# A change to a kernel

A Trainium2 kernel in raw Bass. Each change is traced through the code before it is run; then its result is given, and at the end why.

## The inputs

From the reference program:

~~~python
kernel_name = 'mk_xattn_ffn_d1_seqx_r8_a1cd44'
~~~

The reference program's inputs, by name, type and shape:

~~~text
x: float32 [8, 128, 128]
ctx_2048: float32 [8, 120, 256]
mask_BxS2_if0: int32 [8, 120]
L0_xattn_W_in: float32 [128, 128]
L0_xattn_b_in: float32 [128]
L0_xattn_g_res: float32 [128]
L0_xattn_g_init: float32 [256]
L0_ffn_Wr: float32 [8, 128]
L0_ffn_Wg: float32 [8, 512, 128]
L0_ffn_Wu: float32 [8, 512, 128]
L0_ffn_Wd: float32 [8, 128, 512]
~~~

## The kernel

This version passes the check below. Parts that the changes do not touch are left out, as marked.

~~~python
from contextlib import ExitStack
import numpy as np
import concourse.bass as bass
from concourse import mybir
ALU = mybir.AluOpType
ACT = mybir.ActivationFunctionType
F32 = mybir.dt.float32
F32R = mybir.dt.float32r
BF16 = mybir.dt.bfloat16
I32 = mybir.dt.int32
AX_X = mybir.AxisListType.X
P = 128
B = 8
S = 128
D = 128
CW = 256
PL = 120
E = 8
F = 512
FC = F // P
HALVES = 2
HB = B // HALVES
HT = HB * S
UNITS = HALVES * FC
RING = 4
AHEAD = UNITS
LEAD = 2
HID = 2
LN_EPS = 1e-5
RMS_EPS = 1e-5
F32_EPS = float(np.finfo(np.float32).eps)
LOW = -3.0e38
C_DECAY, C_DESC, C_ALL = 0, D, D + E
def build(nc, x, ctx_in, mask_t, consts, w_in_t, b_in, g_res, g_init, w_router_t, w_experts, out_t):
    with ExitStack() as stack:
        def sb(name, shape, dt=F32):
            return stack.enter_context(nc.sbuf_tensor(name, shape, dt))
        def psum(name):
            return stack.enter_context(nc.psum_tensor(name, [P, 512], F32))
        def sem(name):
            return stack.enter_context(nc.semaphore(name))
        ps_g = [psum(f"ps_g{i}") for i in range(2)]
        ps_u = [psum(f"ps_u{i}") for i in range(2)]
        ps_x = [psum(f"ps_x{i}") for i in range(2)]
        ps_out = [psum(f"ps_out{i}") for i in range(2)]
        x_sb = sb("x_sb", [P, B, D])
        x_t = sb("x_t", [P, B * S])
        ctx_sb = sb("ctx_sb", [PL, B, CW])
        ctx_sq = sb("ctx_sq", [PL, B, CW])
        patch = sb("patch", [PL, B, D])
        ctx_ss = sb("ctx_ss", [PL, B])
        ctx_ms = sb("ctx_ms", [PL, B])
        ctx_rms = sb("ctx_rms", [PL, B])
        con = sb("con", [P, C_ALL])
        ones = sb("ones", [P, P])
        ident = sb("ident", [P, P])
# ... lines 57 to 62 left out
        seq_rows = sb("seq_rows", [B, B, PL], BF16)
        seq_cols = sb("seq_cols", [PL, B, B], BF16)
        expert_rows = sb("expert_rows", [2 * E, E, P])
        row_pick = sb("row_pick", [2 * E, 2, P], F32R)
        w_in_sb = sb("w_in_sb", [P, D])
        w_in_g = sb("w_in_g", [P, D])
        w_in_c = sb("w_in_c", [P, D])
        g_res_sb = sb("g_res_sb", [P, 1])
        b_in_sb = sb("b_in_sb", [1, D])
        g_init_sb = sb("g_init_sb", [P, D])
        w_router = sb("w_router", [P, E])
        half_neg = sb("half_neg", [P, 8])
        mask_i = sb("mask_i", [PL, B], I32)
        mask_f = sb("mask_f", [PL, B])
# ... lines 77 to 79 left out
        bound = sb("bound", [B, S])
        plug = sb("plug", [B, S])
        plug_b = sb("plug_b", [B, S], BF16)
        pick = sb("pick", [PL, B * S])
        mix = sb("mix", [PL, B, S])
        stats = sb("stats", [P, 2, B, 6])
        mv = sb("mv", [P, 2, B, 2])
        var_e = sb("var_e", [P, 2, B])
        rstd = sb("rstd", [P, 2, B])
        x_h = sb("x_h", [P, B, D])
        x1 = sb("x1", [P, B, D])
        xr = sb("xr", [P, B, D])
        xr_t = sb("xr_t", [P, B * S])
        xr_hi = sb("xr_hi", [P, B * S], F32R)
        xr_lo = sb("xr_lo", [P, B * S], F32R)
# ... lines 95 to 101 left out
        both = sb("both", [P, B, E])
# ... lines 103 to 125 left out
        y_sb = sb("y_sb", [P, B * S])
        decay = con[0:PL, C_DECAY:C_DECAY + PL]
# ... lines 128 to 130 left out
        con_in = sem("con_in")
        mask_in = sem("mask_in")
        win_in = sem("win_in")
        router_in = sem("router_in")
        bias_in = sem("bias_in")
        ginit_in = sem("ginit_in")
# ... lines 137 to 140 left out
        pool_step = sem("pool_step")
        ident_ready = sem("ident_ready")
        tri_ready = sem("tri_ready")
        iota_ready = sem("iota_ready")
        seq_ready = sem("seq_ready")
        win_ready = sem("win_ready")
        winc_ps = sem("winc_ps")
        winc_ready = sem("winc_ready")
        ss_ready = sem("ss_ready")
        rms_ready = sem("rms_ready")
        patch_ready = sem("patch_ready")
        maskf_ready = sem("maskf_ready")
# ... lines 153 to 157 left out
        pick_ready = sem("pick_ready")
        mix_ps = sem("mix_ps")
# ... lines 160 to 167 left out
        x1_ready = sem("x1_ready")
# ... lines 169 to 171 left out
        xrhi_ready = sem("xrhi_ready")
        xrlo_ready = sem("xrlo_ready")
# ... lines 174 to 181 left out
        rowpick_ready = sem("rowpick_ready")
# ... lines 183 to 195 left out
        hidlo_done = sem("hidlo_done")
        down_done = sem("down_done")
        out_done = sem("out_done")
        y_ready = sem("y_ready")
        def cols(h):
            return slice(h * HT, (h + 1) * HT)
        def seqs(h):
            return slice(h * HB, (h + 1) * HB)
        def loads(e, s):
            return 8 * (e - s) + 16
        block = stack.enter_context(nc.Block())
        @block.sync
        def _(sp):
            xv = x.rearrange("b s d -> s b d")
            cv = ctx_in.rearrange("b p c -> p b c")
            sp.dma_start(mask_i[:], mask_t).then_inc(mask_in, 16)
            sp.dma_start(x_sb[:, seqs(0), :], xv[:, seqs(0), :]).then_inc(x_in[0], 16)
            sp.dma_start(ctx_sb[:, seqs(0), :], cv[:, seqs(0), :]).then_inc(ctx_half[0], 16)
            sp.dma_start(x_sb[:, seqs(1), :], xv[:, seqs(1), :]).then_inc(x_in[1], 16)
            sp.dma_start(ctx_sb[:, seqs(1), :], cv[:, seqs(1), :]).then_inc(ctx_half[1], 16)
            sp.dma_start(con[:], consts).then_inc(con_in, 16)
            sp.dma_start(w_router[:], w_router_t).then_inc(router_in, 16)
            for s in range(2):
                sp.dma_start(wg_raw[:, s, :], w_experts[s, :, 0:F]).then_inc(wg_loaded[s], 16)
                sp.dma_start(wud_raw[:, s, :], w_experts[s, :, F:3 * F]).then_inc(wud_loaded[s], 16)
            with sp.Fori(0, E // 2 - 1) as i:
                e = i * 2
                for s in range(2):
                    nxt = w_experts[bass.ds(e + s + 2, 1)].rearrange("a p n -> (a p) n")
                    sp.wait_ge(wghi_ready, e + s + 1)
                    sp.wait_ge(wglo_ready, e + s + 1)
                    sp.dma_start(wg_raw[:, s, :], nxt[:, 0:F]).then_inc(wg_loaded[s], 16)
                    sp.wait_ge(wudhi_ready, e + s + 1)
                    sp.wait_ge(wudlo_ready, e + s + 1)
                    sp.dma_start(wud_raw[:, s, :], nxt[:, F:3 * F]).then_inc(wud_loaded[s], 16)
            for h in range(HALVES):
                sp.wait_ge(y_ready, h + 1)
                sp.dma_start(out_t[h], y_sb[:, cols(h)]).then_inc(stored, 16)
            sp.wait_ge(stored, 16 * HALVES)
        @block.gpsimd
        def _(pool):
            steps = [0]
            def chain(ins):
                steps[0] += 1
                ins.then_inc(pool_step, 1)
                pool.wait_ge(pool_step, steps[0])
            nc.gpsimd.memset(half_neg[:], -0.5)
            nc.gpsimd.memset(ones[:], 1.0)
            nc.gpsimd.memset(seq_cols[:], 0.0)
            nc.gpsimd.memset(seq_rows[:], 0.0)
            chain(nc.gpsimd.memset(expert_rows[:], 0.0))
            nc.gpsimd.affine_select(out=tri[:], in_=ones[0:PL, 0:PL], compare_op=ALU.is_ge, fill=0.0, base=0,
                                    pattern=[[1, PL]], channel_multiplier=-1).then_inc(tri_ready, 1)
            nc.gpsimd.affine_select(out=ident[:], in_=ones[:], compare_op=ALU.is_equal, fill=0.0, base=0,
                                    pattern=[[-1, P]], channel_multiplier=1).then_inc(ident_ready, 1)
            nc.gpsimd.iota(t1_i[:], pattern=[[1, S]], base=1, channel_multiplier=0)
            nc.gpsimd.iota(p1_i[:], pattern=[[0, 1]], base=1, channel_multiplier=1).then_inc(iota_ready, 1)
            nc.gpsimd.memset(seq_cols[:].rearrange("p b m -> p (b m)")[:, 0:B * B:B + 1], 1.0)
            nc.gpsimd.affine_select(out=seq_rows[:], in_=seq_rows[:], compare_op=ALU.not_equal, fill=1.0, base=0,
                                    pattern=[[-1, B], [0, PL]], channel_multiplier=1).then_inc(seq_ready, 1)
            pool.wait_ge(ident_ready, 1)
            nc.gpsimd.tensor_scalar(centre[:], ident[:], 1.0, -1.0 / D, ALU.mult, ALU.add)
            pool.wait_ge(win_in, 32)
            nc.gpsimd.tensor_tensor(w_in_g[:], w_in_sb[:], g_res_sb[:].to_broadcast([P, D]), ALU.mult
                                    ).then_inc(win_ready, 1)
            def power(stage, h):
                pool.wait_ge(var_ready, HALVES * stage + h + 1)
                nc.gpsimd.tensor_tensor(rstd[:, stage, seqs(h)], var_e[:, stage, seqs(h)],
                                        half_neg[:, 0:HB], ALU.pow).then_inc(rstd_ready, 1)
            power(0, 0)
            chain(nc.gpsimd.affine_select(out=expert_rows[:], in_=expert_rows[:], compare_op=ALU.not_equal, fill=1.0,
                                          base=0, pattern=[[-1, E], [0, P]], channel_multiplier=1))
            chain(nc.gpsimd.affine_select(out=expert_rows[:], in_=expert_rows[:], compare_op=ALU.not_equal, fill=1.0,
                                          base=-E, pattern=[[-1, E], [0, P]], channel_multiplier=1))
            nc.gpsimd.tensor_copy(row_pick[:, 0, :], expert_rows[:, 0, :]).then_inc(rowpick_ready, 1)
            power(0, 1)
            pool.wait_ge(ginit_in, 16)
            for h in range(HALVES):
                pool.wait_ge(ctx_half[h], 16)
                nc.gpsimd.tensor_tensor(patch[:, seqs(h), :], ctx_sb[:, seqs(h), 0:D],
                                        g_init_sb[0:PL, :].rearrange("p (a d) -> p a d", a=1
                                                                     ).to_broadcast([PL, HB, D]),
                                        ALU.mult).then_inc(patch_ready, 1)
            pool.wait_ge(ss_ready, B)
            chain(nc.gpsimd.tensor_scalar(ctx_ms[:], ctx_ss[:], 1.0 / CW, RMS_EPS, ALU.mult, ALU.add))
            nc.gpsimd.tensor_tensor(ctx_rms[:], ctx_ms[:], half_neg[0:PL, 0:B], ALU.pow).then_inc(rms_ready, 1)
            def low_gate(e, s):
                pool.wait_ge(wghi_ready, e + 1)
                nc.gpsimd.tensor_tensor(wg_lo[:, s, :], wg_raw[:, s, :], wg_hi[:, s, :].bitcast(F32), ALU.subtract
                                        ).then_inc(wglo_ready, 1)
            def low_updown(e, s):
                pool.wait_ge(wudhi_ready, e + 1)
                nc.gpsimd.tensor_tensor(wud_lo[:, s, :], wud_raw[:, s, :], wud_hi[:, s, :].bitcast(F32), ALU.subtract
                                        ).then_inc(wudlo_ready, 1)
            def low_scaled(e, s, h):
                pool.wait_ge(xshi_ready, HALVES * e + h + 1)
                nc.gpsimd.tensor_tensor(xs_lo[:, s, cols(h)], xs[:, s, cols(h)], xs_hi[:, s, cols(h)].bitcast(F32),
                                        ALU.subtract).then_inc(xslo_ready, 1)
            def expert(e, s, last):
                t = 1 - s
                if not (last and s == 1):
                    rows = expert_rows[:, e + 1, :] if isinstance(e, int) else \
                        expert_rows[:, bass.ds(e + 1, 1), :].rearrange("k a p -> k (a p)")
                    if not isinstance(e, int) or e > 0:
                        pool.wait_ge(spread_ps, HALVES * e)
                    nc.gpsimd.tensor_copy(row_pick[:, t, :], rows).then_inc(rowpick_ready, 1)
                    low_updown(e + 1, t)
                    low_scaled(e + 1, t, 0)
                    low_scaled(e + 1, t, 1)
                if not last:
                    low_gate(e + 2, s)
# ... lines 307 to 319 left out
        def _(act):
            act.dma_start(w_in_sb[:], w_in_t).then_inc(win_in, 16)
            act.dma_start(g_res_sb[:], g_res).then_inc(win_in, 16)
            act.dma_start(b_in_sb[:], b_in).then_inc(bias_in, 16)
            act.dma_start(g_init_sb[:], g_init.to_broadcast([P, D])).then_inc(ginit_in, 16)
            def squares(h):
                act.wait_ge(ctx_half[h], 16)
                for b in range(h * HB, (h + 1) * HB):
                    nc.scalar.activation(ctx_sq[:, b, :], ctx_sb[:, b, :], ACT.Square, accum_out=ctx_ss[:, b:b + 1]
                                         ).then_inc(ss_ready, 1)
            def copy_xt(h):
                act.wait_ge(xt_ps, h + 1)
                nc.scalar.activation(x_t[:, cols(h)], ps_x[h][:], ACT.Copy).then_inc(xt_ready, 1)
            copy_xt(0)
            act.wait_ge(winc_ps, 1)
            nc.scalar.activation(w_in_c[:], ps_out[1][:, 0:D], ACT.Copy).then_inc(winc_ready, 1)
            squares(0)
            copy_xt(1)
            squares(1)
            def round_gate(e, s):
                act.wait_ge(wg_loaded[s], loads(e, s))
                nc.scalar.activation(wg_hi[:, s, :], wg_raw[:, s, :], ACT.Copy).then_inc(wghi_ready, 1)
            def round_updown(e, s):
                act.wait_ge(wud_loaded[s], loads(e, s))
                nc.scalar.activation(wud_hi[:, s, :], wud_raw[:, s, :], ACT.Copy).then_inc(wudhi_ready, 1)
            round_gate(0, 0)
            round_gate(1, 1)
            round_updown(0, 0)
            for h in range(HALVES):
                act.wait_ge(xrt_ps, h + 1)
                nc.scalar.activation(xr_t[:, cols(h)], ps_g[h][:], ACT.Copy).then_inc(xrt_ready, 1)
                act.wait_ge(xrt_ready, h + 1)
                nc.scalar.activation(xr_hi[:, cols(h)], xr_t[:, cols(h)], ACT.Copy).then_inc(xrhi_ready, 1)
            def relu(n, g, fresh):
                act.wait_ge(g_done, n + 1)
                if not fresh:
                    act.wait_ge(hid_done, n - AHEAD + 1)
                nc.scalar.activation(relu_g[:, g % AHEAD, :], ps_g[g % 2][:], ACT.Relu).then_inc(relu_done, 1)
            def high(n, g, fresh):
                act.wait_ge(hid_done, n + 1)
                if not fresh:
                    act.wait_ge(down_done, n - RING + 1)
                nc.scalar.activation(hid_hi[:, g % RING, :], hid[:, g % HID, :], ACT.Copy).then_inc(hidhi_done, 1)
            def round_scaled(e, s, h):
                act.wait_ge(xs_ready, HALVES * e + h + 1)
                nc.scalar.activation(xs_hi[:, s, cols(h)], xs[:, s, cols(h)], ACT.Copy).then_inc(xshi_ready, 1)
            relu(0, 0, True)
            act.wait_ge(lgm_ready, 1)
            nc.scalar.activation(ex[:], lgm[:], ACT.Exp).then_inc(ex_ready, 1)
            for n in range(1, 3):
                relu(n, n, True)
            act.wait_ge(top2_ready, 1)
            nc.scalar.activation(ex2[:], top[:, 1, :], ACT.Exp).then_inc(ex2_ready, 1)
            for n in range(3, 7):
                relu(n, n, True)
            act.wait_ge(weight_ps, 1)
            nc.scalar.activation(weight_t[:, cols(0)], ps_x[0][0:2 * E, :], ACT.Copy).then_inc(weightt_ready, 1)
            relu(7, 7, True)
            round_scaled(0, 0, 0)
            round_scaled(0, 0, 1)
            high(0, 0, True)
            def expert(e, s, first, last):
                for u in range(UNITS):
                    k = UNITS * e + u
                    if not (last and s == 1 and u == UNITS - 1):
                        high(k + 1, u + 1, first and s == 0 and u + 1 < RING)
                    if not (last and s == 1):
                        relu(k + AHEAD, u, False)
                        if u == 1:
                            if not (first and s == 0):
                                act.wait_ge(down_done, UNITS * e)
                            round_updown(e + 1, 1 - s)
                        if u in (3, 5):
                            round_scaled(e + 1, 1 - s, (u - 3) // 2)
                    if u == 4 and not last:
                        act.wait_ge(g_done, UNITS * (e + 1))
                        round_gate(e + 2, s)
            for s in range(2):
# ... lines 398 to 404 left out
        def _(dve):
            steps = [0]
            def step(ins):
                steps[0] += 1
                ins.then_inc(dve_step, 1)
                return steps[0]
            def chain(ins):
                dve.wait_ge(dve_step, step(ins))
            def row_stats(src, stage, h):
                for j in range(h * HB, (h + 1) * HB):
                    last = nc.vector.bn_stats(stats[:, stage, j, :], src[:, j, :])
                return step(last)
            def moments(stage, h, stats_at):
                dve.wait_ge(dve_step, stats_at)
                for j in range(h * HB, (h + 1) * HB):
                    last = nc.vector.bn_aggr(mv[:, stage, j, :], stats[:, stage, j, :])
                chain(last)
                scale, shift = (1.0 + RMS_EPS, RMS_EPS * LN_EPS) if stage == 0 else (1.0, LN_EPS)
                nc.vector.tensor_scalar(var_e[:, stage, seqs(h)], mv[:, stage, seqs(h), 1], scale, shift,
                                        ALU.mult, ALU.add).then_inc(var_ready, 1)
            dve.wait_ge(iota_ready, 1)
            nc.vector.tensor_copy(t1[:], t1_i[:])
            step(nc.vector.tensor_copy(p1[:], p1_i[:]))
            dve.wait_ge(mask_in, 16)
            nc.vector.tensor_copy(mask_f[:], mask_i[:]).then_inc(maskf_ready, 1)
            dve.wait_ge(csum_ready, 1)
            chain(nc.vector.tensor_scalar(wrap[:], ps_u[0][0:PL, 0:B], 0.5, float(S), ALU.is_lt, ALU.mult))
            chain(nc.vector.tensor_tensor(bpos[:], ps_u[0][0:PL, 0:B], wrap[:], ALU.add))
            for h in range(HALVES):
                nc.vector.tensor_tensor(hit[:, seqs(h), :],
                                        t1[:].rearrange("p (a t) -> p a t", a=1).to_broadcast([PL, HB, S]),
                                        bpos[:, seqs(h)].rearrange("p (b a) -> p b a", a=1).to_broadcast([PL, HB, S]),
                                        ALU.is_equal).then_inc(hit_ready, 1)
            dve.wait_ge(x_in[0], 16)
            at0 = row_stats(x_sb, 0, 0)
            moments(0, 0, at0)
            dve.wait_ge(count_ready, 1)
            chain(nc.vector.tensor_scalar(bound[:], ps_u[1][0:B, 0:S], 1.0, None, ALU.min))
            chain(nc.vector.tensor_tensor_scan(plug[:], ones[0:B, 0:S], bound[:], 0.0, ALU.mult, ALU.add))
            nc.vector.tensor_scalar(plug_b[:], plug[:], 1.0, float(PL), ALU.max, ALU.min).then_inc(plug_ready, 1)
            dve.wait_ge(x_in[1], 16)
            at1 = row_stats(x_sb, 0, 1)
            for h in range(HALVES):
                dve.wait_ge(plug_bc, h + 1)
                nc.vector.tensor_scalar(pick[:, cols(h)], ps_out[h][0:PL, :], p1[:], None, ALU.is_equal
                                        ).then_inc(pick_ready, 1)
            moments(0, 1, at1)
            def add_projection(h):
                dve.wait_ge(rstd_ready, h + 1)
                dve.wait_ge(proj_ps, h + 1)
                for j in range(HB):
                    b = h * HB + j
                    last = nc.vector.scalar_tensor_tensor(x_h[:, b, :], ps_g[h][:, j * D:(j + 1) * D],
                                                          rstd[:, 0, b:b + 1], x_sb[:, b, :], ALU.mult, ALU.add)
                last.then_inc(xh_ready, 1)
            def scale_mix(h):
                dve.wait_ge(rms_ready, 1)
                dve.wait_ge(mix_ps, h + 1)
                nc.vector.tensor_tensor(mix[:, seqs(h), :], ps_u[h][0:PL, :].rearrange("p (b t) -> p b t", b=HB),
                                        ctx_rms[:, seqs(h)].rearrange("p (b a) -> p b a", a=1
                                                                      ).to_broadcast([PL, HB, S]),
                                        ALU.mult).then_inc(mix_ready, 1)
            def add_depooled(h):
                dve.wait_ge(depool_ps, h + 1)
                dve.wait_ge(xh_ready, h + 1)
                nc.vector.tensor_tensor(x1[:, seqs(h), :], x_h[:, seqs(h), :],
                                        ps_x[h][:].rearrange("p (b d) -> p b d", b=HB), ALU.add
                                        ).then_inc(x1_ready, 1)
                dve.wait_ge(x1_ready, h + 1)
            def normalise(h):
                dve.wait_ge(rstd_ready, HALVES + h + 1)
                for j in range(h * HB, (h + 1) * HB):
                    last = nc.vector.tensor_scalar(xr[:, j, :], x1[:, j, :], mv[:, 1, j, 0:1], rstd[:, 1, j:j + 1],
                                                   ALU.subtract, ALU.mult)
                last.then_inc(xr_ready, 1)
            add_projection(0)
            scale_mix(0)
            scale_mix(1)
            add_projection(1)
            add_depooled(0)
            at0 = row_stats(x1, 1, 0)
            moments(1, 0, at0)
            add_depooled(1)
            at1 = row_stats(x1, 1, 1)
            moments(1, 1, at1)
            normalise(0)
            normalise(1)
            for h in range(HALVES):
                dve.wait_ge(xrhi_ready, h + 1)
                nc.vector.tensor_tensor(xr_lo[:, cols(h)], xr_t[:, cols(h)], xr_hi[:, cols(h)].bitcast(F32),
                                        ALU.subtract).then_inc(xrlo_ready, 1)
            def wide(v):
                return v.rearrange("p (b a) -> p b a", a=1).to_broadcast([P, B, E])
            logits = ps_u[0][:, 0:B * E].rearrange("p (b e) -> p b e", b=B)
            dve.wait_ge(con_in, 16)
            dve.wait_ge(logits_ps, 1)
            chain(nc.vector.reduce_max(top[:, 0, :], logits, AX_X))
            nc.vector.tensor_tensor(lgm[:], logits, wide(top[:, 0, :]), ALU.subtract).then_inc(lgm_ready, 1)
            dve.wait_ge(lgm_ready, 1)
            chain(nc.vector.scalar_tensor_tensor(tie[:, 0], lgm[:], 0.0, desc, ALU.is_equal, ALU.mult))
# ... lines 505 to 531 left out
            nc.vector.tensor_tensor(weight_hl[:, :, E:2 * E], weight[:], weight_hl[:, :, 0:E].bitcast(F32),
                                    ALU.subtract).then_inc(weight_ready, 1)
            dve.wait_ge(weight_ps, 2)
            nc.vector.tensor_copy(weight_t[:, cols(1)], ps_x[1][0:2 * E, :]).then_inc(weightt_ready, 1)
            def scale_tokens(e, s, h, fresh):
                dve.wait_ge(spread_ps, HALVES * e + h + 1)
                if not fresh:
                    dve.wait_ge(u_done, UNITS * (e - 1))
                    dve.wait_ge(xslo_ready, HALVES * (e - 2) + h + 1)
                nc.vector.tensor_tensor(xs[:, s, cols(h)], xr_t[:, cols(h)], ps_x[h][:], ALU.mult
                                        ).then_inc(xs_ready, 1)
            for h in range(HALVES):
                scale_tokens(0, 0, h, True)
            for h in range(HALVES):
                dve.wait_ge(xshi_ready, h + 1)
                nc.vector.tensor_tensor(xs_lo[:, 0, cols(h)], xs[:, 0, cols(h)], xs_hi[:, 0, cols(h)].bitcast(F32),
                                        ALU.subtract).then_inc(xslo_ready, 1)
            def hidden(n, g, fresh):
                dve.wait_ge(relu_done, n + 1)
                dve.wait_ge(u_done, n + 1)
                if not fresh:
                    dve.wait_ge(hidhi_done, n - HID + 1)
                    dve.wait_ge(hidlo_done, n - HID + 1)
                nc.vector.tensor_tensor(hid[:, g % HID, :], relu_g[:, g % AHEAD, :], ps_u[g % 2][:], ALU.mult
                                        ).then_inc(hid_done, 1)
            def low(n, g, fresh):
                dve.wait_ge(hidhi_done, n + 1)
                if not fresh:
                    dve.wait_ge(down_done, n - RING + 1)
                nc.vector.tensor_tensor(hid_lo[:, g % RING, :], hid[:, g % HID, :],
                                        hid_hi[:, g % RING, :].bitcast(F32), ALU.subtract).then_inc(hidlo_done, 1)
            hidden(0, 0, True)
            hidden(1, 1, True)
            low(0, 0, True)
            def expert(e, s, first, last):
                for u in range(UNITS):
                    k = UNITS * e + u
                    end = last and s == 1
                    if not (end and u + 1 >= UNITS):
                        low(k + 1, u + 1, first and s == 0 and u + 1 < RING)
                    if not (end and u + LEAD >= UNITS):
                        hidden(k + LEAD, u + LEAD, False)
                    if u in (2, 4) and not end:
                        scale_tokens(e + 1, 1 - s, (u - 2) // 2, first and s == 0)
            for s in range(2):
                expert(s, s, True, False)
            with dve.Fori(1, E // 2 - 1) as i:
                for s in range(2):
                    expert(i * 2 + s, s, False, False)
            for s in range(2):
                expert(E - 2 + s, s, False, True)
            for h in range(HALVES):
                dve.wait_ge(out_done, h + 1)
                nc.vector.tensor_copy(y_sb[:, cols(h)], ps_out[h][:]).then_inc(y_ready, 1)
        @block.tensor
        def _(pe):
            def transpose_half(src, dst, h, done):
                for j in range(HB):
                    last = nc.tensor.transpose(dst[:, j * S:(j + 1) * S], src[:, h * HB + j, :], ident[:])
                last.then_inc(done, 1)
            pe.wait_ge(tri_ready, 1)
            pe.wait_ge(maskf_ready, 1)
            nc.tensor.matmul(ps_u[0][0:PL, 0:B], tri[:], mask_f[:], start=True, stop=True).then_inc(csum_ready, 1)
            pe.wait_ge(ident_ready, 1)
            pe.wait_ge(x_in[0], 16)
            transpose_half(x_sb, ps_x[0], 0, xt_ps)
            pe.wait_ge(win_ready, 1)
            nc.tensor.matmul(ps_out[1][:, 0:D], centre[:], w_in_g[:], start=True, stop=True).then_inc(winc_ps, 1)
            pe.wait_ge(seq_ready, 1)
            for b in range(B):
# ... lines 602 to 606 left out
            transpose_half(x_sb, ps_x[1], 1, xt_ps)
            def project(h):
                pe.wait_ge(winc_ready, 1)
                pe.wait_ge(xt_ready, h + 1)
                for j in range(HB):
                    b = h * HB + j
                    last = nc.tensor.matmul(ps_g[h][:, j * D:(j + 1) * D], x_t[:, b * S:(b + 1) * S], w_in_c[:],
                                            start=True, stop=True)
                last.then_inc(proj_ps, 1)
            project(0)
            pe.wait_ge(plug_ready, 1)
            for h in range(HALVES):
                for j in range(HB):
                    last = nc.tensor.matmul(ps_out[h][0:PL, j * S:(j + 1) * S], seq_rows[:, h * HB + j, :], plug_b[:],
                                            start=True, stop=True)
                last.then_inc(plug_bc, 1)
            project(1)
            pe.wait_ge(bias_in, 16)
            for h in range(HALVES):
                for j in range(HB):
                    nc.tensor.matmul(ps_x[h][:, j * D:(j + 1) * D], ones[0:1, :], b_in_sb[:], start=(j == 0),
                                     stop=False, skip_group_check=True)
            pe.wait_ge(con_in, 16)
            for h in range(HALVES):
                pe.wait_ge(pick_ready, h + 1)
                nc.tensor.matmul(ps_u[h][0:PL, :], decay, pick[:, cols(h)], start=True, stop=True).then_inc(mix_ps, 1)
            for h in range(HALVES):
                pe.wait_ge(mix_ready, h + 1)
                pe.wait_ge(patch_ready, h + 1)
                for j in range(HB):
                    last = nc.tensor.matmul(ps_x[h][:, j * D:(j + 1) * D], mix[:, h * HB + j, :],
                                            patch[:, h * HB + j, :], start=False, stop=(j == HB - 1),
                                            skip_group_check=True)
                last.then_inc(depool_ps, 1)
            for h in range(HALVES):
                pe.wait_ge(x1_ready, h + 1)
                for j in range(HB):
                    nc.tensor.matmul(ps_out[h][:, j * S:(j + 1) * S], x1[:, h * HB + j, :], ident[:],
                                     start=(j == 0), stop=False, skip_group_check=True)
            for h in range(HALVES):
                pe.wait_ge(xr_ready, h + 1)
                transpose_half(xr, ps_g[h], h, xrt_ps)
# ... lines 649 to 655 left out
            def three(o, w_h, w_l, v_h, v_l, start, stop):
                nc.tensor.matmul(o, w_h, v_h, start=start, stop=False, skip_group_check=True)
                nc.tensor.matmul(o, w_h, v_l, start=False, stop=False, skip_group_check=True)
                return nc.tensor.matmul(o, w_l, v_h, start=False, stop=stop, skip_group_check=True)
            def gate(e, s, u, fresh):
                h, fc = u // FC, u % FC
                if u == 0:
                    pe.wait_ge(wglo_ready, e + 1)
                if not fresh:
                    pe.wait_ge(relu_done, UNITS * e + u - 1)
                c = slice(fc * P, (fc + 1) * P)
                three(ps_g[u % 2][:], wg_hi[:, s, c], wg_lo[:, s, c], xr_hi[:, cols(h)], xr_lo[:, cols(h)],
                      True, True).then_inc(g_done, 1)
            def up(e, s, u, fresh):
                h, fc = u // FC, u % FC
                if u == 0:
                    pe.wait_ge(wudlo_ready, e + 1)
                if u % FC == 0:
                    pe.wait_ge(xslo_ready, HALVES * e + h + 1)
                if not fresh:
                    pe.wait_ge(hid_done, UNITS * e + u - 1)
                c = slice(fc * P, (fc + 1) * P)
                three(ps_u[u % 2][:], wud_hi[:, s, c], wud_lo[:, s, c], xs_hi[:, s, cols(h)], xs_lo[:, s, cols(h)],
                      True, True).then_inc(u_done, 1)
            def down(e, s, u, last):
                h, fc = u // FC, u % FC
                n = UNITS * e + u
                pe.wait_ge(hidhi_done, n + 1)
                pe.wait_ge(hidlo_done, n + 1)
                c = slice(F + fc * D, F + (fc + 1) * D)
                end = last and s == 1 and fc == FC - 1
                ins = three(ps_out[h][:], wud_hi[:, s, c], wud_lo[:, s, c], hid_hi[:, u % RING, :],
                            hid_lo[:, u % RING, :], False, end)
                ins.then_inc(out_done if end else down_done, 1)
            def spread(e, s, h, fresh):
                pe.wait_ge(rowpick_ready, e + 1)
                if not fresh:
                    pe.wait_ge(xs_ready, HALVES * (e - 1) + h + 1)
                nc.tensor.matmul(ps_x[h][:], row_pick[:, s, :], weight_t[:, cols(h)], start=True, stop=True
                                 ).then_inc(spread_ps, 1)
            for u in range(AHEAD):
                if u == 0:
                    pe.wait_ge(xrlo_ready, 1)
                if u == FC:
                    pe.wait_ge(xrlo_ready, 2)
                gate(0, 0, u, u < 2)
                if u == AHEAD - 3:
# ... lines 703 to 708 left out
            for h in range(HALVES):
                pe.wait_ge(weightt_ready, HALVES)
                spread(0, 0, h, True)
            for u in range(LEAD):
                up(0, 0, u, u < 2)
            def expert(e, s, first, last):
                for u in range(UNITS):
                    end = last and s == 1
                    if not end:
                        gate(e + 1, 1 - s, u, False)
                    if u + LEAD < UNITS:
                        up(e, s, u + LEAD, False)
                    elif not end:
                        up(e + 1, 1 - s, u + LEAD - UNITS, False)
                    down(e, s, u, last)
                    if u in (1, 3) and not end:
                        spread(e + 1, 1 - s, (u - 1) // 2, False)
# ... lines 726 to 733 left out
def constants():
    con = np.zeros((P, C_ALL), np.float32)
    i = np.arange(P)
    logp = np.float64(np.float32(-0.001))
    decay = -np.expm1(logp)
    k = i[:, None] - i[None, :]
    con[:, C_DECAY:C_DECAY + P] = np.where(k >= 0, np.exp(logp) * decay ** np.maximum(k, 0), 0.0)
    con[:, C_DESC:C_DESC + E] = E - np.arange(E)
    return con
def kernel(x, ctx_2048, mask_BxS2_if0, L0_xattn_W_in, L0_xattn_b_in, L0_xattn_g_res, L0_xattn_g_init,
# ... lines 744 to 746 left out
    con = constants()
# ... lines 748 to 764 left out
    args = [nc.dram_tensor(k, v.shape, mybir.dt.from_np(v.dtype), kind="ExternalInput").ap()
            for k, v in arrays.items()]
    out_t = nc.dram_tensor("out_t", (HALVES, D, HT), F32, kind="ExternalOutput").ap()
# ... lines 768 to 772 left out
~~~

## The check

Each version is built for the chip and then run in the instruction-level simulator with its race detector on. The run must end, and the outputs must be finite and agree with the reference within bounds. A version can fail by a data race, a semaphore race, a deadlock, NaN or inf, wrong values, a read of memory that it has not written, or a refusal by the build. The simulator fills memory that was never written with NaN and refuses most reads of bytes that still belong to an earlier tile.

## Change 1, to the kernel above

~~~diff
--- before.py
+++ after.py
@@ -47,7 +47,7 @@
         x_t = sb("x_t", [P, B * S])
         ctx_sb = sb("ctx_sb", [PL, B, CW])
         ctx_sq = sb("ctx_sq", [PL, B, CW])
-        patch = sb("patch", [PL, B, D])
+        patch = sb("patch", [PL + 1, B, D])
         ctx_ss = sb("ctx_ss", [PL, B])
         ctx_ms = sb("ctx_ms", [PL, B])
         ctx_rms = sb("ctx_rms", [PL, B])
@@ -68,7 +68,6 @@
         w_in_g = sb("w_in_g", [P, D])
         w_in_c = sb("w_in_c", [P, D])
         g_res_sb = sb("g_res_sb", [P, 1])
-        b_in_sb = sb("b_in_sb", [1, D])
         g_init_sb = sb("g_init_sb", [P, D])
         w_router = sb("w_router", [P, E])
         half_neg = sb("half_neg", [P, 8])
@@ -80,8 +79,10 @@
         bound = sb("bound", [B, S])
         plug = sb("plug", [B, S])
         plug_b = sb("plug_b", [B, S], BF16)
-        pick = sb("pick", [PL, B * S])
-        mix = sb("mix", [PL, B, S])
+        pick = sb("pick", [PL, B * S], F32R)
+        decay_hi = sb("decay_hi", [PL, PL], F32R)
+        decay_lo = sb("decay_lo", [PL, PL], F32R)
+        mix = sb("mix", [P, B, S])
         stats = sb("stats", [P, 2, B, 6])
         mv = sb("mv", [P, 2, B, 2])
         var_e = sb("var_e", [P, 2, B])
@@ -143,6 +144,8 @@
         tri_ready = sem("tri_ready")
         iota_ready = sem("iota_ready")
         seq_ready = sem("seq_ready")
+        zeros_ready = sem("zeros_ready")
+        decay_ready = sem("decay_ready")
         win_ready = sem("win_ready")
         winc_ps = sem("winc_ps")
         winc_ready = sem("winc_ready")
@@ -196,7 +199,7 @@
         hidlo_done = sem("hidlo_done")
         down_done = sem("down_done")
         out_done = sem("out_done")
-        y_ready = sem("y_ready")
+        y_ready = [sem(f"y_ready{i}") for i in range(HALVES)]
         def cols(h):
             return slice(h * HT, (h + 1) * HT)
         def seqs(h):
@@ -210,10 +213,10 @@
             cv = ctx_in.rearrange("b p c -> p b c")
             sp.dma_start(mask_i[:], mask_t).then_inc(mask_in, 16)
             sp.dma_start(x_sb[:, seqs(0), :], xv[:, seqs(0), :]).then_inc(x_in[0], 16)
+            sp.dma_start(con[:], consts).then_inc(con_in, 16)
             sp.dma_start(ctx_sb[:, seqs(0), :], cv[:, seqs(0), :]).then_inc(ctx_half[0], 16)
             sp.dma_start(x_sb[:, seqs(1), :], xv[:, seqs(1), :]).then_inc(x_in[1], 16)
             sp.dma_start(ctx_sb[:, seqs(1), :], cv[:, seqs(1), :]).then_inc(ctx_half[1], 16)
-            sp.dma_start(con[:], consts).then_inc(con_in, 16)
             sp.dma_start(w_router[:], w_router_t).then_inc(router_in, 16)
             for s in range(2):
                 sp.dma_start(wg_raw[:, s, :], w_experts[s, :, 0:F]).then_inc(wg_loaded[s], 16)
@@ -229,7 +232,7 @@
                     sp.wait_ge(wudlo_ready, e + s + 1)
                     sp.dma_start(wud_raw[:, s, :], nxt[:, F:3 * F]).then_inc(wud_loaded[s], 16)
             for h in range(HALVES):
-                sp.wait_ge(y_ready, h + 1)
+                sp.wait_ge(y_ready[h], 1)
                 sp.dma_start(out_t[h], y_sb[:, cols(h)]).then_inc(stored, 16)
             sp.wait_ge(stored, 16 * HALVES)
         @block.gpsimd
@@ -240,19 +243,21 @@
                 ins.then_inc(pool_step, 1)
                 pool.wait_ge(pool_step, steps[0])
             nc.gpsimd.memset(half_neg[:], -0.5)
-            nc.gpsimd.memset(ones[:], 1.0)
-            nc.gpsimd.memset(seq_cols[:], 0.0)
-            nc.gpsimd.memset(seq_rows[:], 0.0)
-            chain(nc.gpsimd.memset(expert_rows[:], 0.0))
+            chain(nc.gpsimd.memset(ones[:], 1.0))
             nc.gpsimd.affine_select(out=tri[:], in_=ones[0:PL, 0:PL], compare_op=ALU.is_ge, fill=0.0, base=0,
                                     pattern=[[1, PL]], channel_multiplier=-1).then_inc(tri_ready, 1)
             nc.gpsimd.affine_select(out=ident[:], in_=ones[:], compare_op=ALU.is_equal, fill=0.0, base=0,
                                     pattern=[[-1, P]], channel_multiplier=1).then_inc(ident_ready, 1)
             nc.gpsimd.iota(t1_i[:], pattern=[[1, S]], base=1, channel_multiplier=0)
             nc.gpsimd.iota(p1_i[:], pattern=[[0, 1]], base=1, channel_multiplier=1).then_inc(iota_ready, 1)
+            pool.wait_ge(zeros_ready, 3)
             nc.gpsimd.memset(seq_cols[:].rearrange("p b m -> p (b m)")[:, 0:B * B:B + 1], 1.0)
             nc.gpsimd.affine_select(out=seq_rows[:], in_=seq_rows[:], compare_op=ALU.not_equal, fill=1.0, base=0,
                                     pattern=[[-1, B], [0, PL]], channel_multiplier=1).then_inc(seq_ready, 1)
+            chain(nc.gpsimd.affine_select(out=expert_rows[:], in_=expert_rows[:], compare_op=ALU.not_equal, fill=1.0,
+                                          base=0, pattern=[[-1, E], [0, P]], channel_multiplier=1))
+            chain(nc.gpsimd.affine_select(out=expert_rows[:], in_=expert_rows[:], compare_op=ALU.not_equal, fill=1.0,
+                                          base=-E, pattern=[[-1, E], [0, P]], channel_multiplier=1))
             pool.wait_ge(ident_ready, 1)
             nc.gpsimd.tensor_scalar(centre[:], ident[:], 1.0, -1.0 / D, ALU.mult, ALU.add)
             pool.wait_ge(win_in, 32)
@@ -262,23 +267,21 @@
                 pool.wait_ge(var_ready, HALVES * stage + h + 1)
                 nc.gpsimd.tensor_tensor(rstd[:, stage, seqs(h)], var_e[:, stage, seqs(h)],
                                         half_neg[:, 0:HB], ALU.pow).then_inc(rstd_ready, 1)
-            power(0, 0)
-            chain(nc.gpsimd.affine_select(out=expert_rows[:], in_=expert_rows[:], compare_op=ALU.not_equal, fill=1.0,
-                                          base=0, pattern=[[-1, E], [0, P]], channel_multiplier=1))
-            chain(nc.gpsimd.affine_select(out=expert_rows[:], in_=expert_rows[:], compare_op=ALU.not_equal, fill=1.0,
-                                          base=-E, pattern=[[-1, E], [0, P]], channel_multiplier=1))
-            nc.gpsimd.tensor_copy(row_pick[:, 0, :], expert_rows[:, 0, :]).then_inc(rowpick_ready, 1)
-            power(0, 1)
-            pool.wait_ge(ginit_in, 16)
-            for h in range(HALVES):
+            def scale_patches(h):
                 pool.wait_ge(ctx_half[h], 16)
-                nc.gpsimd.tensor_tensor(patch[:, seqs(h), :], ctx_sb[:, seqs(h), 0:D],
+                nc.gpsimd.tensor_tensor(patch[0:PL, seqs(h), :], ctx_sb[:, seqs(h), 0:D],
                                         g_init_sb[0:PL, :].rearrange("p (a d) -> p a d", a=1
                                                                      ).to_broadcast([PL, HB, D]),
                                         ALU.mult).then_inc(patch_ready, 1)
+            pool.wait_ge(ginit_in, 16)
+            scale_patches(0)
+            power(0, 0)
+            scale_patches(1)
             pool.wait_ge(ss_ready, B)
             chain(nc.gpsimd.tensor_scalar(ctx_ms[:], ctx_ss[:], 1.0 / CW, RMS_EPS, ALU.mult, ALU.add))
             nc.gpsimd.tensor_tensor(ctx_rms[:], ctx_ms[:], half_neg[0:PL, 0:B], ALU.pow).then_inc(rms_ready, 1)
+            power(0, 1)
+            nc.gpsimd.tensor_copy(row_pick[:, 0, :], expert_rows[:, 0, :]).then_inc(rowpick_ready, 1)
             def low_gate(e, s):
                 pool.wait_ge(wghi_ready, e + 1)
                 nc.gpsimd.tensor_tensor(wg_lo[:, s, :], wg_raw[:, s, :], wg_hi[:, s, :].bitcast(F32), ALU.subtract
@@ -320,8 +323,9 @@
         def _(act):
             act.dma_start(w_in_sb[:], w_in_t).then_inc(win_in, 16)
             act.dma_start(g_res_sb[:], g_res).then_inc(win_in, 16)
-            act.dma_start(b_in_sb[:], b_in).then_inc(bias_in, 16)
             act.dma_start(g_init_sb[:], g_init.to_broadcast([P, D])).then_inc(ginit_in, 16)
+            act.dma_start(patch[PL:PL + 1, :, :],
+                          b_in.rearrange("a (c d) -> a c d", c=1).to_broadcast([1, B, D])).then_inc(bias_in, 16)
             def squares(h):
                 act.wait_ge(ctx_half[h], 16)
                 for b in range(h * HB, (h + 1) * HB):
@@ -330,6 +334,8 @@
             def copy_xt(h):
                 act.wait_ge(xt_ps, h + 1)
                 nc.scalar.activation(x_t[:, cols(h)], ps_x[h][:], ACT.Copy).then_inc(xt_ready, 1)
+            act.wait_ge(con_in, 16)
+            nc.scalar.activation(decay_hi[:], decay, ACT.Copy).then_inc(decay_ready, 1)
             copy_xt(0)
             act.wait_ge(winc_ps, 1)
             nc.scalar.activation(w_in_c[:], ps_out[1][:, 0:D], ACT.Copy).then_inc(winc_ready, 1)
@@ -366,14 +372,14 @@
             relu(0, 0, True)
             act.wait_ge(lgm_ready, 1)
             nc.scalar.activation(ex[:], lgm[:], ACT.Exp).then_inc(ex_ready, 1)
-            for n in range(1, 3):
-                relu(n, n, True)
+            relu(1, 1, True)
             act.wait_ge(top2_ready, 1)
             nc.scalar.activation(ex2[:], top[:, 1, :], ACT.Exp).then_inc(ex2_ready, 1)
-            for n in range(3, 7):
+            for n in range(2, 6):
                 relu(n, n, True)
             act.wait_ge(weight_ps, 1)
             nc.scalar.activation(weight_t[:, cols(0)], ps_x[0][0:2 * E, :], ACT.Copy).then_inc(weightt_ready, 1)
+            relu(6, 6, True)
             relu(7, 7, True)
             round_scaled(0, 0, 0)
             round_scaled(0, 0, 1)
@@ -391,6 +397,9 @@
                             round_updown(e + 1, 1 - s)
                         if u in (3, 5):
                             round_scaled(e + 1, 1 - s, (u - 3) // 2)
+                    if last and s == 1 and u == 5:
+                        act.wait_ge(out_done, 1)
+                        nc.scalar.activation(y_sb[:, cols(0)], ps_out[0][:], ACT.Copy).then_inc(y_ready[0], 1)
                     if u == 4 and not last:
                         act.wait_ge(g_done, UNITS * (e + 1))
                         round_gate(e + 2, s)
@@ -422,11 +431,15 @@
                 scale, shift = (1.0 + RMS_EPS, RMS_EPS * LN_EPS) if stage == 0 else (1.0, LN_EPS)
                 nc.vector.tensor_scalar(var_e[:, stage, seqs(h)], mv[:, stage, seqs(h), 1], scale, shift,
                                         ALU.mult, ALU.add).then_inc(var_ready, 1)
+            nc.vector.memset(seq_cols[:], 0.0).then_inc(zeros_ready, 1)
+            nc.vector.memset(seq_rows[:], 0.0).then_inc(zeros_ready, 1)
+            nc.vector.memset(expert_rows[:], 0.0).then_inc(zeros_ready, 1)
+            chain(nc.vector.memset(mix[96:P, :, :], 1.0))
+            dve.wait_ge(mask_in, 16)
+            nc.vector.tensor_copy(mask_f[:], mask_i[:]).then_inc(maskf_ready, 1)
             dve.wait_ge(iota_ready, 1)
             nc.vector.tensor_copy(t1[:], t1_i[:])
             step(nc.vector.tensor_copy(p1[:], p1_i[:]))
-            dve.wait_ge(mask_in, 16)
-            nc.vector.tensor_copy(mask_f[:], mask_i[:]).then_inc(maskf_ready, 1)
             dve.wait_ge(csum_ready, 1)
             chain(nc.vector.tensor_scalar(wrap[:], ps_u[0][0:PL, 0:B], 0.5, float(S), ALU.is_lt, ALU.mult))
             chain(nc.vector.tensor_tensor(bpos[:], ps_u[0][0:PL, 0:B], wrap[:], ALU.add))
@@ -437,13 +450,16 @@
                                         ALU.is_equal).then_inc(hit_ready, 1)
             dve.wait_ge(x_in[0], 16)
             at0 = row_stats(x_sb, 0, 0)
-            moments(0, 0, at0)
             dve.wait_ge(count_ready, 1)
             chain(nc.vector.tensor_scalar(bound[:], ps_u[1][0:B, 0:S], 1.0, None, ALU.min))
             chain(nc.vector.tensor_tensor_scan(plug[:], ones[0:B, 0:S], bound[:], 0.0, ALU.mult, ALU.add))
             nc.vector.tensor_scalar(plug_b[:], plug[:], 1.0, float(PL), ALU.max, ALU.min).then_inc(plug_ready, 1)
+            moments(0, 0, at0)
             dve.wait_ge(x_in[1], 16)
             at1 = row_stats(x_sb, 0, 1)
+            dve.wait_ge(decay_ready, 1)
+            nc.vector.tensor_tensor(decay_lo[:], decay, decay_hi[:].bitcast(F32), ALU.subtract
+                                    ).then_inc(decay_ready, 1)
             for h in range(HALVES):
                 dve.wait_ge(plug_bc, h + 1)
                 nc.vector.tensor_scalar(pick[:, cols(h)], ps_out[h][0:PL, :], p1[:], None, ALU.is_equal
@@ -460,7 +476,7 @@
             def scale_mix(h):
                 dve.wait_ge(rms_ready, 1)
                 dve.wait_ge(mix_ps, h + 1)
-                nc.vector.tensor_tensor(mix[:, seqs(h), :], ps_u[h][0:PL, :].rearrange("p (b t) -> p b t", b=HB),
+                nc.vector.tensor_tensor(mix[0:PL, seqs(h), :], ps_u[h][0:PL, :].rearrange("p (b t) -> p b t", b=HB),
                                         ctx_rms[:, seqs(h)].rearrange("p (b a) -> p b a", a=1
                                                                       ).to_broadcast([PL, HB, S]),
                                         ALU.mult).then_inc(mix_ready, 1)
@@ -481,18 +497,20 @@
             scale_mix(0)
             scale_mix(1)
             add_projection(1)
+            def low_tokens(h):
+                dve.wait_ge(xrhi_ready, h + 1)
+                nc.vector.tensor_tensor(xr_lo[:, cols(h)], xr_t[:, cols(h)], xr_hi[:, cols(h)].bitcast(F32),
+                                        ALU.subtract).then_inc(xrlo_ready, 1)
             add_depooled(0)
             at0 = row_stats(x1, 1, 0)
             moments(1, 0, at0)
             add_depooled(1)
             at1 = row_stats(x1, 1, 1)
+            normalise(0)
             moments(1, 1, at1)
-            normalise(0)
             normalise(1)
-            for h in range(HALVES):
-                dve.wait_ge(xrhi_ready, h + 1)
-                nc.vector.tensor_tensor(xr_lo[:, cols(h)], xr_t[:, cols(h)], xr_hi[:, cols(h)].bitcast(F32),
-                                        ALU.subtract).then_inc(xrlo_ready, 1)
+            low_tokens(0)
+            low_tokens(1)
             def wide(v):
                 return v.rearrange("p (b a) -> p b a", a=1).to_broadcast([P, B, E])
             logits = ps_u[0][:, 0:B * E].rearrange("p (b e) -> p b e", b=B)
@@ -567,9 +585,11 @@
                 for u in range(UNITS):
                     k = UNITS * e + u
                     end = last and s == 1
+                    if end and u + LEAD < UNITS:
+                        hidden(k + LEAD, u + LEAD, False)
                     if not (end and u + 1 >= UNITS):
                         low(k + 1, u + 1, first and s == 0 and u + 1 < RING)
-                    if not (end and u + LEAD >= UNITS):
+                    if not end:
                         hidden(k + LEAD, u + LEAD, False)
                     if u in (2, 4) and not end:
                         scale_tokens(e + 1, 1 - s, (u - 2) // 2, first and s == 0)
@@ -580,9 +600,8 @@
                     expert(i * 2 + s, s, False, False)
             for s in range(2):
                 expert(E - 2 + s, s, False, True)
-            for h in range(HALVES):
-                dve.wait_ge(out_done, h + 1)
-                nc.vector.tensor_copy(y_sb[:, cols(h)], ps_out[h][:]).then_inc(y_ready, 1)
+            dve.wait_ge(out_done, 2)
+            nc.vector.tensor_copy(y_sb[:, cols(1)], ps_out[1][:]).then_inc(y_ready[1], 1)
         @block.tensor
         def _(pe):
             def transpose_half(src, dst, h, done):
@@ -613,36 +632,29 @@
                     last = nc.tensor.matmul(ps_g[h][:, j * D:(j + 1) * D], x_t[:, b * S:(b + 1) * S], w_in_c[:],
                                             start=True, stop=True)
                 last.then_inc(proj_ps, 1)
-            project(0)
             pe.wait_ge(plug_ready, 1)
+            pe.wait_ge(winc_ready, 1)
             for h in range(HALVES):
                 for j in range(HB):
                     last = nc.tensor.matmul(ps_out[h][0:PL, j * S:(j + 1) * S], seq_rows[:, h * HB + j, :], plug_b[:],
                                             start=True, stop=True)
                 last.then_inc(plug_bc, 1)
+            project(0)
+            pe.wait_ge(decay_ready, 2)
+            for h in range(HALVES):
+                pe.wait_ge(pick_ready, h + 1)
+                nc.tensor.matmul(ps_u[h][0:PL, :], decay_hi[:], pick[:, cols(h)], start=True, stop=False)
+                nc.tensor.matmul(ps_u[h][0:PL, :], decay_lo[:], pick[:, cols(h)], start=False, stop=True
+                                 ).then_inc(mix_ps, 1)
             project(1)
             pe.wait_ge(bias_in, 16)
-            for h in range(HALVES):
-                for j in range(HB):
-                    nc.tensor.matmul(ps_x[h][:, j * D:(j + 1) * D], ones[0:1, :], b_in_sb[:], start=(j == 0),
-                                     stop=False, skip_group_check=True)
-            pe.wait_ge(con_in, 16)
-            for h in range(HALVES):
-                pe.wait_ge(pick_ready, h + 1)
-                nc.tensor.matmul(ps_u[h][0:PL, :], decay, pick[:, cols(h)], start=True, stop=True).then_inc(mix_ps, 1)
             for h in range(HALVES):
                 pe.wait_ge(mix_ready, h + 1)
                 pe.wait_ge(patch_ready, h + 1)
                 for j in range(HB):
-                    last = nc.tensor.matmul(ps_x[h][:, j * D:(j + 1) * D], mix[:, h * HB + j, :],
-                                            patch[:, h * HB + j, :], start=False, stop=(j == HB - 1),
-                                            skip_group_check=True)
+                    last = nc.tensor.matmul(ps_x[h][:, j * D:(j + 1) * D], mix[0:PL + 1, h * HB + j, :],
+                                            patch[:, h * HB + j, :], start=True, stop=True)
                 last.then_inc(depool_ps, 1)
-            for h in range(HALVES):
-                pe.wait_ge(x1_ready, h + 1)
-                for j in range(HB):
-                    nc.tensor.matmul(ps_out[h][:, j * S:(j + 1) * S], x1[:, h * HB + j, :], ident[:],
-                                     start=(j == 0), stop=False, skip_group_check=True)
             for h in range(HALVES):
                 pe.wait_ge(xr_ready, h + 1)
                 transpose_half(xr, ps_g[h], h, xrt_ps)
@@ -709,6 +721,11 @@
             for h in range(HALVES):
                 pe.wait_ge(weightt_ready, HALVES)
                 spread(0, 0, h, True)
+            for h in range(HALVES):
+                pe.wait_ge(x1_ready, h + 1)
+                for j in range(HB):
+                    nc.tensor.matmul(ps_out[h][:, j * S:(j + 1) * S], x1[:, h * HB + j, :], ident[:],
+                                     start=(j == 0), stop=False, skip_group_check=True)
             for u in range(LEAD):
                 up(0, 0, u, u < 2)
             def expert(e, s, first, last):
~~~

### Trace

1. Hunks in order.
- `patch` grows to 121 partitions and `b_in_sb` goes. `pick` becomes F32R, `decay_hi`/`decay_lo` are new, and `mix` has 128 partitions.
- Semaphores: `zeros_ready` and `decay_ready` are new; `y_ready` becomes a list of two.
- SP: the `con` DMA moves earlier, and the stores wait on `y_ready[h]`.
- Pool: three zero memsets leave, with a wait on `zeros_ready` 3. The `expert_rows` selects move up; `scale_patches`, `power` and the `row_pick` copy are reordered.
- ACT: bias DMA into `patch[120]`, `decay_hi`, a relu reorder, and a `y_sb` half 0 copy at the last expert, u = 5.
- DVE: zero memsets, ones into `mix[96:P]`, `moments(0, 0)` later, `decay_lo`, `normalise(0)` before `moments(1, 1)`, `hidden` before `low` in the last expert, and only y half 1.
- PE: plug broadcast before `project(0)`, split decay matmuls, K = 121 depool, and residual matmuls moved after `spread(0, 0, ...)`.

2. Bias row. Does anything leave partition 120 of `patch` or `mix` unwritten? The ACT queue's DMA writes `patch[PL:PL + 1, :, :]` from a [1,1,128] view broadcast to [1,8,128], 16 on `bias_in`. Pool writes `patch[0:PL, ...]`, disjoint partitions. `chain(nc.vector.memset(mix[96:P, :, :], 1.0))` starts at partition 96 and is waited on before later DVE work; `scale_mix` then overwrites 0..119 only, so 120 stays 1.0. PE waits `bias_in` 16, `mix_ready` h+1 and `patch_ready` h+1. Each product is patches plus 1.0 times the bias, which equals the old sum. Every byte of both K = 121 operands has a writer ordered first.

3. Depool banks. Each column group of `ps_x[h]` is now one matmul with `start=True, stop=True`. The Trainium skill (PSUM page) says `first_mm` clears bits over the bank, not data, so j = 1 does not damage j = 0. The old contents of `ps_x[h]` are read by `copy_xt(h)`; `project(h)` waits `xt_ready` h+1 earlier on PE. The overwrite is ordered.

4. Decay split. `decay_ready`: ACT makes it 1 after `con_in` 16; DVE waits 1, writes `decay_lo`, makes it 2; PE waits 2. The DVE increment cannot precede ACT's, so neither wait has two possible sources. DVE's read of `con` inherits the DMA completion through ACT. `pick` holds 0/1, exact in F32R, and hi plus lo keeps nearly all of the fp32 decay. Both matmul operands are F32R; the output is 512 fp32 columns, one bank, start True then False. For `ps_u[0]` and `ps_u[1]`, the old readers (`wrap`, `bpos`, `bound`) are chained before `pick_ready` is raised. The removed PE wait on `con_in` leaves no printed PE reader of `con`.

5. Zero memsets. Could Pool use `seq_rows`, `seq_cols` or `expert_rows` before DVE zeroes them? DVE issues the three memsets before any wait; Pool waits for all 3. Both `expert_rows` selects are chained, and `row_pick` copies afterwards. `ones` is chained at step 1 before the selects; DVE's scan reads it after `iota_ready`, issued after that chain. `half_neg` precedes the chained memset on Pool. `power(0, 0)` follows many later waited chains.

6. PE reorder. The plug broadcast writes `ps_out[1]`, which ACT reads for `w_in_c`. The old order was protected by `project(0)`; the new explicit `pe.wait_ge(winc_ready, 1)` stands before the broadcast. That closes it.

7. Start-up deadlock. DVE needs `plug_bc`, PE needs `plug_ready` and `winc_ready`; ACT reaches `winc_ready` through `con_in`, `xt_ps` 1 and `winc_ps`. PE then waits `decay_ready` 2, which DVE raises before `pick`. Pool waits `var_ready` 1 (after plug), then `ss_ready` 8, needing ACT's `copy_xt(1)`, whose transpose PE issues before the plug wait. `power(0, 1)` needs `var_ready` 2, after `pick`, before `add_projection(0)`. `scale_mix(0)` needs `rms_ready`, raised before that `power`. No cycle appears.

8. DVE step counts. `moments(0, 0, at0)` after two more chains waits on a value already passed. `at1` stays valid across `normalise(0)`, which adds no step. `normalise(0)` needs `rstd_ready` 3, thus `var_ready` 3 from `moments(1, 0)`. Pool's stage 1 calls sit in left-out lines; `power(1, 0)` needs only what was raised before. Its count can be met without `moments(1, 1)` if it precedes `power(1, 1)`, which the counting in `rstd_ready` already demands.

9. Residual move. `ps_out[h]` now gets x1 after the spreads and before any `down`. The last reader of that bank is `pick`, done long before `x1_ready`. j = 0 clears bits, j = 1..3 overwrite, `down` accumulates with `start=False`. Printed code has no other use between; lines 649 to 655 and 703 to 708 are left out.

10. Relu order. ACT now does relu 0, ex, relu 1, ex2, relu 2..5, weight copy, relu 6 and 7. `gate(0, 0, 5)` needs `relu_done` 4, from relu 0..3, available before the `weight_ps` wait. `gate` 7 needs 6, from relu 0..5. The block after gate 5 therefore can be reached; no cycle. Dropping relu 2 ahead of ex2 only matters if `logits_ps` comes late, yet ACT already waited `lgm_ready` after relu 0.

11. Last expert, e = 7, k = 56..63. DVE at u = 0: `hidden(58)` waits `hidhi_done` 57, `hidlo_done` 57; `low(56)` was issued at the prior u = 7. It writes `hid` slot 0; the following `low(57)` reads slot 1. Middle, u = 3: `hidden(61)` needs `hidlo_done` 60, from `low(59)` at u = 2. Final, u = 5: `hidden(63)`, then `low(62)`; u = 6: `low(63)`. `up(61)` on PE follows `down(58)`, needing `hidlo_done` 59, already issued. Earlier experts keep the old order.

12. Early output. ACT at u = 5 has done `high(62)`, which needs `down_done` 59, from down u = 2. Then `out_done` 1 comes from `down` u = 3, needing hidhi 60 and hidlo 60, neither behind this copy. `high(63)` waits `down_done` 60, which down u = 4 raises because u = 3 raised `out_done`; that needs hidhi/hidlo 61, available. `out_done` 1 can only be u = 3, 2 only u = 7. PE writes `ps_out[1]` meanwhile, another bank. Each `y_ready[h]` has one writer, so no shared count between ACT and DVE.

13. Growth is 960 bytes minus 512 per partition, small; the full total cannot be formed. Weighing: no fault found on the printed lines. The riskiest new access is the broadcast into `ps_out[1]` ahead of `project(0)`, closed by `pe.wait_ge(winc_ready, 1)`; the next is ACT's early read of `ps_out[0]`, closed by `act.wait_ge(out_done, 1)`. The forecast is a pass.

Verdict before the run: it passes the check (chance of passing: 88 in 100).

### Result

The version passed the check.

## Why change 1 passed

A near version failed with a data race:

~~~text
PsumBankConflict: PSUM bank conflict (core 0): PE WRITE(ps_out1) and the earlier Activation READ(ps_out1) both use PSUM bank 7, partitions 0-31, and nothing orders them: the earlier instruction is Activation instruction #7 and engine PE is only synchronized with Activation instructions through #0.
Prior Instruction I-261 : ACT Activation wait:S[winc_ps]>=1 out=[dt.float32@w_in_c_set:[[128, 128], [1, 128]]] in=[dt.float32@ps_out1_set:[[512, 128], [1, 128]], 0, 1, 0] func=ActivationFunctionType.Copy  update:S[winc_ready]++1
[cut]
~~~

From that version to this one:

~~~diff
--- before.py
+++ after.py
@@ -257,9 +257,6 @@
             chain(nc.gpsimd.affine_select(out=expert_rows[:], in_=expert_rows[:], compare_op=ALU.not_equal, fill=1.0,
                                           base=0, pattern=[[-1, E], [0, P]], channel_multiplier=1))
-            rows_at = steps[0] + 1
-            nc.gpsimd.affine_select(out=expert_rows[:], in_=expert_rows[:], compare_op=ALU.not_equal, fill=1.0,
-                                    base=-E, pattern=[[-1, E], [0, P]], channel_multiplier=1
-                                    ).then_inc(pool_step, 1)
-            steps[0] = rows_at
+            chain(nc.gpsimd.affine_select(out=expert_rows[:], in_=expert_rows[:], compare_op=ALU.not_equal, fill=1.0,
+                                          base=-E, pattern=[[-1, E], [0, P]], channel_multiplier=1))
             pool.wait_ge(ident_ready, 1)
             nc.gpsimd.tensor_scalar(centre[:], ident[:], 1.0, -1.0 / D, ALU.mult, ALU.add)
@@ -637,4 +634,5 @@
                 last.then_inc(proj_ps, 1)
             pe.wait_ge(plug_ready, 1)
+            pe.wait_ge(winc_ready, 1)
             for h in range(HALVES):
                 for j in range(HB):
~~~

The easiest place to break was the plug broadcast, moved ahead of `project(0)`. It writes `ps_out[1][0:PL, ...]` for h = 1, while ACT copies `ps_out[1][:, 0:D]` into `w_in_c`. In the kernel before the change, `project(0)` ran first, and its `pe.wait_ge(winc_ready, 1)` protected the bank. Now the explicit `pe.wait_ge(winc_ready, 1)` before the loop does so. `pe.wait_ge(plug_ready, 1)` cannot replace it: the printed DVE waits leading to `plug_ready` follow Pool, loads and PE, with no wait on an ACT result.

The near version lacked that line. Its message names PE WRITE(ps_out1) against Activation READ(ps_out1) in bank 7, partitions 0-31. The instruction given is I-261, which waits on `winc_ps` and increments `winc_ready`, so the pair is certain.

The deciding rule, in the message and on the Trainium skill's PSUM page, is that two engines' accesses to one bank and quadrant must be ordered, reads included. The page says the hardware does not arbitrate and raises `PSUM_COLLISION`. The other hunk turns a hand-written step, which raised `pool_step` without waiting at once, into a `chain` that does wait; that wait is on the Pool queue and does not touch this pair. Behaviour on a chip was not run.

The trace in hindsight. The forecast was right. Step 6 decided it: it named the lost protection of `project(0)` and the added wait that restores it. One phrase is false. Step 5 says `power(0, 0)` "follows many later waited chains"; after the chained `ones` memset there are two, the `expert_rows` selects. Nothing rests on the count. The semaphore values in steps 8, 10, 11 and 12 recount correctly. Steps 8 and 9 rested partly on left-out lines, for Pool's stage 1 calls and for other uses of `ps_out`; the passing run settles both within the simulator, along with the deadlock doubts of steps 7, 10, 11 and 12.

To carry over. When matmuls are moved ahead of a block on the PE queue, list the waits inside that block and check whether another engine's read of the bank now written was ordered only by one of them.
